# Pre-normalised graph layer: edge messages, segment sum, normalised residual update

A Trainium2 kernel in raw Bass, and a series of changes to it. Each change is traced through the code, then its result is given.

The edge loop gathers source rows with gpsimd, normalises them on the vector engine, runs the two-layer message network on the tensor and scalar engines, and stores messages with their destination to DRAM. A histogram of the sorted destinations becomes `table`, which gives every group of 256 nodes a first window of 128 message rows and a count of extra 256-row windows. The node loop normalises x, multiplies by `ws`, adds the windows into PSUM through one-hot selection matrices, then applies relu, the second normalisation and the residual. Both loops are software pipelines over rings of 8, 4 or 2 slots, and per-block semaphore counts order the engines. Extra windows pass through four slots of `win_x` and `sel_x`, which `x_used`, `s_winx` and `x_sel` hand between sp, the vector engine and the tensor engine.

## The reference

~~~python
import numpy as np
import jax
import jax.numpy as jnp
def _softmax(x, axis=-1):
    return jax.nn.softmax(x, axis=axis)
def _gelu(x):
    return jax.nn.gelu(x, approximate=True)
def _silu(x):
    return jax.nn.silu(x)
def _sigmoid(x):
    return jax.nn.sigmoid(x)
def _layernorm(x, axis=-1, eps=1e-05):
    m = jnp.mean(x, axis=axis, keepdims=True)
    v = jnp.var(x, axis=axis, keepdims=True)
    return (x - m) / jnp.sqrt(v + eps)
def _scatter_add(tgt, idx, src, axis=0):
    return tgt.at[idx].add(src)
def _segment_sum(src, seg, n):
    return jax.ops.segment_sum(src, seg, n)
kernel_name = 'mk_gnn_preln_d1_gnn_r64_f679d0'
def setup_inputs(seed: int=0):
    np.random.seed(seed)
    _w = jnp.asarray
    def _rec_inputs():
        import jax
        import jax.numpy as jnp
        _gk = jax.random.key(seed)
        x = -0.0003713 + 1 * jax.random.normal(jax.random.fold_in(_gk, 1), (100000, 128), jnp.float32)
        src = jax.random.randint(jax.random.fold_in(_gk, 2), (50000,), 0, 100000, jnp.int32)
        dst = jnp.minimum((100000 * jax.random.uniform(jax.random.fold_in(_gk, 3), (50000,)) ** 2.0).astype(jnp.int32), 99999)
        _o = jnp.argsort(dst, stable=True)
        src = src[_o]
        dst = dst[_o]
        edge_attr_16 = -5.3897e-05 + 0.999841 * jax.random.normal(jax.random.fold_in(_gk, 12), (50000, 16), jnp.float32)
        edge_type_2 = jax.random.randint(jax.random.fold_in(_gk, 13), (50000,), 0, 2, jnp.int32)
        return (x, src, dst, edge_attr_16, edge_type_2)
    x, src, dst, edge_attr_16, edge_type_2 = _rec_inputs()
    def _L0_gnn_setup():
        import jax, jax.numpy as jnp
        import numpy as np
        N = 100000
        E = 25000
        IN_DIM = 128
        EDGE_DIM = 16
        HID = 128
        MSG_IN = IN_DIM + EDGE_DIM + 2
        LN_EPS = 1e-05
        def _layernorm(x, gamma, beta):
            mu = jnp.mean(x, axis=-1, keepdims=True)
            var = jnp.mean(jnp.square(x - mu), axis=-1, keepdims=True)
            return (x - mu) * jax.lax.rsqrt(var + LN_EPS) * gamma + beta
        key = jax.random.key(seed)
        ks = jax.random.split(key, 16)
        s = 1.0 / np.sqrt(MSG_IN)
        s2 = 1.0 / np.sqrt(HID)
        s3 = 1.0 / np.sqrt(IN_DIM)
        return {'h': jax.random.normal(ks[0], (N, IN_DIM), dtype=jnp.float32), 'e_feat': jax.random.normal(ks[1], (E, EDGE_DIM), dtype=jnp.float32), 'src': jax.random.randint(ks[2], (E,), 0, N, dtype=jnp.int32), 'dst': jax.random.randint(ks[3], (E,), 0, N, dtype=jnp.int32), 'e_type': jax.random.randint(ks[4], (E,), 0, 2, dtype=jnp.int32), 'W1': jax.random.uniform(ks[5], (MSG_IN, HID), jnp.float32, -s, s), 'b1': jax.random.uniform(ks[6], (HID,), jnp.float32, -s, s), 'W2': jax.random.uniform(ks[7], (HID, HID), jnp.float32, -s2, s2), 'b2': jax.random.uniform(ks[8], (HID,), jnp.float32, -s2, s2), 'Ws': jax.random.uniform(ks[9], (IN_DIM, HID), jnp.float32, -s3, s3), 'bs': jax.random.uniform(ks[10], (HID,), jnp.float32, -s3, s3), 'gamma': jnp.ones((HID,), jnp.float32), 'beta': jnp.zeros((HID,), jnp.float32)}
    _L0_gnn_all = _L0_gnn_setup()
    _L0_gnn_in = {k: v for k, v in _L0_gnn_all.items() if k in ('W1', 'b1', 'W2', 'b2', 'Ws', 'bs', 'gamma', 'beta')}
    del _L0_gnn_all
    return {'x': x, 'src': src, 'dst': dst, 'edge_attr_16': edge_attr_16, 'edge_type_2': edge_type_2, 'L0_gnn_W1': _L0_gnn_in['W1'], 'L0_gnn_b1': _L0_gnn_in['b1'], 'L0_gnn_W2': _L0_gnn_in['W2'], 'L0_gnn_b2': _L0_gnn_in['b2'], 'L0_gnn_Ws': _L0_gnn_in['Ws'], 'L0_gnn_bs': _L0_gnn_in['bs'], 'L0_gnn_gamma': _L0_gnn_in['gamma'], 'L0_gnn_beta': _L0_gnn_in['beta']}
def reference(x, src, dst, edge_attr_16, edge_type_2, L0_gnn_W1, L0_gnn_b1, L0_gnn_W2, L0_gnn_b2, L0_gnn_Ws, L0_gnn_bs, L0_gnn_gamma, L0_gnn_beta):
    import jax
    import jax.numpy as jnp
    def _L0_gnn_ref(h, e_feat, src, dst, e_type, W1, b1, W2, b2, Ws, bs, gamma, beta):
        import jax, jax.numpy as jnp
        import numpy as np
        N = 100000
        E = 25000
        IN_DIM = 128
        EDGE_DIM = 16
        HID = 128
        MSG_IN = IN_DIM + EDGE_DIM + 2
        LN_EPS = 1e-05
        def _layernorm(x, gamma, beta):
            mu = jnp.mean(x, axis=-1, keepdims=True)
            var = jnp.mean(jnp.square(x - mu), axis=-1, keepdims=True)
            return (x - mu) * jax.lax.rsqrt(var + LN_EPS) * gamma + beta
        onehot = jax.nn.one_hot(e_type, 2, dtype=jnp.float32)
        z = jnp.concatenate([h[src], e_feat, onehot], axis=-1)
        m = jax.nn.relu(z @ W1 + b1) @ W2 + b2
        m_sum = jax.ops.segment_sum(m, dst, num_segments=N)
        out = h @ Ws + bs + m_sum
        out = jax.nn.relu(out)
        return _layernorm(out, gamma, beta)
    h = jnp.maximum(_layernorm(x, axis=-1), 0.0)
    x = x + _L0_gnn_ref(h, edge_attr_16, src, dst, edge_type_2, L0_gnn_W1, L0_gnn_b1, L0_gnn_W2, L0_gnn_b2, L0_gnn_Ws, L0_gnn_bs, L0_gnn_gamma, L0_gnn_beta)
    return x
_drawn_inputs = setup_inputs
def setup_inputs(seed=0):
    import zlib
    import numpy as np
    out = dict(_drawn_inputs(seed))
    spreads = {'L0_gnn_gamma': (1.0, 0.2), 'L0_gnn_beta': (0.0, 0.1)}
    factors = {}
    for name, (base, spread) in spreads.items():
        noise = np.random.default_rng([zlib.crc32(name.encode()), seed]).standard_normal(out[name].shape)
        drawn = base * np.exp(spread * noise) if base else spread * noise
        out[name] = jnp.asarray(drawn.astype(out[name].dtype))
    for name, factor in factors.items():
        out[name] = (out[name] * factor).astype(out[name].dtype)
    return out
~~~

## The kernel

This version passes the check below.

~~~python
from contextlib import ExitStack
import numpy as np
import concourse.bass as bass
from concourse import mybir
P = 128
D = 128
N = 100000
E = 50000
EF = 16
TYPES = 2
G = 4
BLK = G * P
EB = -(-E // BLK)
ET = EB * G
EP = EB * BLK
NB = -(-N // BLK)
NP = NB * BLK
PAIR = 2 * P
PAIRS = NP // PAIR
ROW = D + 4
DST = D
QL = 32
QH = -(-PAIRS // QL)
PAIR_BITS, QL_BITS = 8, 5
EPS = 1e-5
U = 8
R = 4
PEEL = 1
C_ID = 0
C_SLOT = C_ID + P
C_BASE = C_SLOT + PAIR
C_QL = C_BASE + PAIRS
C_TRI = C_QL + QL
C_ROWS = C_TRI + P
C_TYPE = C_ROWS + P
C_EPS = C_TYPE + 1
C_END = C_EPS + 1
assert 1 << PAIR_BITS == PAIR and 1 << QL_BITS == QL and QH <= P
class Step:
    def __init__(self, turn, slot):
        self.turn, self.slot = turn, slot
    @property
    def n(self):
        return self.turn * U + self.slot
    def back(self, k):
        return Step(self.turn + (self.slot - k) // U, (self.slot - k) % U)
    def use(self, ring):
        return self.turn * (U // ring) + self.slot // ring
    def exists(self, total):
        return not isinstance(self.turn, int) or 0 <= self.n < total
def run_blocks(eng, total, lag, step):
    turns = total // U
    for n in range(PEEL * U):
        step(Step(n // U, n % U))
    with eng.Fori(PEEL, turns) as turn:
        for slot in range(U):
            step(Step(turn, slot))
    for n in range(turns * U, total + lag):
        step(Step(n // U, n % U))
def build(nc, x, src, dst, dst_next, type_rows, ef_rows, w1, b1, w2, b2, ws, bs, gamma, beta, consts, out):
    f32, bf16, i32 = mybir.dt.float32, mybir.dt.bfloat16, mybir.dt.int32
    ALU, ACT = mybir.AluOpType, mybir.ActivationFunctionType
    AX = mybir.AxisListType
    messages = nc.dram_tensor("messages", (EP + 2 * P, ROW), f32, kind="Internal").ap()
    msg_store = messages[0:EP, :].rearrange("(p b g) r -> b p g r", p=P, g=G)
    x_rows = x.rearrange("(b q p k) d -> b p q (k d)", q=2, p=P, k=2)
    out_rows = out.rearrange("(b q p k) d -> b p q (k d)", q=2, p=P, k=2)
    ctx = ExitStack()
    with ctx:
        def sb(name, shape, dt=f32):
            return ctx.enter_context(nc.sbuf_tensor(name, shape, dt))
        def pb(name, shape, dt=f32):
            return ctx.enter_context(nc.psum_tensor(name, shape, dt))
        def sem(name):
            return ctx.enter_context(nc.semaphore(name))
        cst = sb("cst", [P, C_END])
        ident = cst[:, C_ID:C_ID + P]
        slot_of = cst[:, C_SLOT:C_SLOT + PAIR]
        tri = cst[:, C_TRI:C_TRI + P]
        w1_x = sb("w1_x", [D, D])
        w1_e = sb("w1_e", [TYPES + EF, D])
        w2_sb = sb("w2_sb", [D, D])
        ws_sb = sb("ws_sb", [D, D])
        b1_col = sb("b1_col", [D, 1])
        b2_bc = sb("b2_bc", [P, D])
        bs_bc = sb("bs_bc", [P, BLK])
        gamma_bc = sb("gamma_bc", [P, D])
        beta_bc = sb("beta_bc", [P, D])
        pick_rows = sb("pick_rows", [P, P], bf16)
        bs_parts = sb("bs_parts", [P, BLK], bf16)
        bs_hi = sb("bs_hi", [P, BLK], bf16)
        bs_rest = sb("bs_rest", [P, BLK])
        src_sb = sb("src_sb", [P, ET], i32)
        dst_sb = sb("dst_sb", [P, ET], i32)
        next_sb = sb("next_sb", [P, ET], i32)
        dst_f = sb("dst_f", [P, ET])
        next_f = sb("next_f", [P, ET])
        q_int = sb("q_int", [P, 2, ET], i32)
        q_f = sb("q_f", [P, 2, ET])
        hot_h = sb("hot_h", [P, ET, QH], bf16)
        hot_l = sb("hot_l", [P, ET, QL], bf16)
        falls = sb("falls", [P, 2])
        ones = sb("ones", [P, P])
        count = sb("count", [QH, QL])
        upto = sb("upto", [QH, QL])
        total = sb("total", [QH, 2])
        offset = sb("offset", [QH, 2])
        is_sorted = sb("is_sorted", [QH, 2])
        tab_f = sb("tab_f", [QH, QL, 2])
        tab_i = sb("tab_i", [QH, QL, 2], i32)
        table = sb("table", [1, QH * QL * 2], i32)
        pad_rows = sb("pad_rows", [P, 2, ROW])
        xg = sb("xg", [P, U, G, D])
        idx = sb("idx", [P, U, G], i32)
        ty = sb("ty", [TYPES, R, BLK], i32)
        ez = sb("ez", [TYPES + EF, R, BLK])
        msg = sb("msg", [P, R, G, ROW])
        stats = sb("stats", [P, 2, G, 6])
        moments = sb("moments", [P, R, G, 2])
        std = sb("std", [P, R, G])
        rstd = sb("rstd", [P, 2, G])
        xn = sb("xn", [P, 2, G, D])
        hT = sb("hT", [D, 2, BLK])
        tT = sb("tT", [D, 2, BLK])
        xb = sb("xb", [P, U, G, D])
        win = sb("win", [P, R, 2, ROW])
        sel = sb("sel", [P, 2, 2, PAIR])
        win_x = sb("win_x", [P, 4, 2, ROW])
        sel_x = sb("sel_x", [P, 4, 2, PAIR])
        r = sb("r", [P, R, G, D])
        stats2 = sb("stats2", [P, 2, G, 6])
        moments2 = sb("moments2", [P, R, G, 2])
        std2 = sb("std2", [P, R, G])
        rstd2 = sb("rstd2", [P, 2, G])
        y = sb("y", [P, R, G, D])
        ps_t = [pb(f"ps_t{i}", [D, BLK]) for i in range(2)]
        ps_z = [pb(f"ps_z{i}", [D, BLK]) for i in range(2)]
        ps_m = [pb(f"ps_m{i}", [P, BLK]) for i in range(2)]
        ps_q = pb("ps_q", [QH, BLK])
        s_idx = sem("src_loaded")
        s_lists = sem("dst_loaded")
        s_cst = sem("consts_loaded")
        s_w = sem("weights_loaded")
        s_gather = [sem(f"gathered{i}") for i in range(U)]
        s_ez = [sem(f"edge_feats_loaded{i}") for i in range(R)]
        s_ty = [sem(f"types_loaded{i}") for i in range(R)]
        s_mst = [sem(f"messages_stored{i}") for i in range(R)]
        s_pad = sem("pad_rows_stored")
        s_tab = sem("table_ready")
        s_x = [sem(f"x_loaded{i}") for i in range(U)]
        s_win = [sem(f"windows_loaded{i}") for i in range(R)]
        s_winx = [sem(f"extra_windows_loaded{i}") for i in range(4)]
        s_out = [sem(f"out_stored{i}") for i in range(R)]
        s_set = sem("setup_chain")
        s_passed = sem("waits_passed")
        s_fill = sem("fills_done")
        s_bias = sem("bias_parts_ready")
        s_hot = sem("one_hots_ready")
        s_hist = sem("histogram_ready")
        s_tot = sem("totals_ready")
        s_off = sem("offsets_ready")
        s_tabi = sem("table_computed")
        e_idx = sem("edge_indices")
        e_stats = sem("edge_stats")
        e_mom = sem("edge_moments")
        e_std = sem("edge_std")
        e_rstd = sem("edge_rstd")
        e_norm = sem("edge_normed")
        e_type = sem("edge_types_hot")
        e_tr = sem("edge_transposed")
        e_h = sem("edge_hT")
        e_z = sem("edge_z")
        e_t = sem("edge_tT")
        e_m = sem("edge_m")
        e_msg = sem("edge_msg")
        n_stats = sem("node_stats")
        n_mom = sem("node_moments")
        n_std = sem("node_std")
        n_rstd = sem("node_rstd")
        n_norm = sem("node_normed")
        n_tr = sem("node_transposed")
        n_h = sem("node_hT")
        n_sel = sem("node_sel")
        n_xb = sem("node_x_beta")
        n_u = sem("node_u")
        n_r = sem("node_r")
        n_stats2 = sem("node_stats2")
        n_mom2 = sem("node_moments2")
        n_std2 = sem("node_std2")
        n_rstd2 = sem("node_rstd2")
        n_cen = sem("node_centred")
        n_y = sem("node_y")
        x_sel = [sem(f"extra_sel{i}") for i in range(4)]
        x_used = [sem(f"extra_used{i}") for i in range(4)]
        def extra_slot(s, q):
            return 2 * (s.slot % 2) + q
        def wait_ahead(eng, semaphore, value):
            eng.wait_ge(semaphore, value)
            eng.sem_inc(s_passed, 1)
        def load_table(eng, s):
            row = table[0:1, bass.ds(s.n * 4, 4)]
            _, v = nc.values_load_multi_w_load_instructions(
                row, engines=[eng.engine], min_val=0, max_val=EP,
                skip_runtime_bounds_check_because="the table's entries are at most EP by its construction")
            return v
        block = ctx.enter_context(nc.Block())
        @block.sync
        def _(sp):
            sp.dma_start(src_sb[:, :], src).then_inc(s_idx, 16)
            sp.dma_start(dst_sb[:, :], dst).then_inc(s_lists, 16)
            sp.dma_start(next_sb[:, :], dst_next).then_inc(s_lists, 16)
            sp.dma_start(cst[:, :], consts).then_inc(s_cst, 16)
            sp.dma_start(w1_x[:, :], w1[0:D, :]).then_inc(s_w, 16)
            sp.dma_start(w1_e[0:TYPES, :], w1[D + EF:D + EF + TYPES, :]).then_inc(s_w, 16)
            sp.dma_start(w1_e[TYPES:TYPES + EF, :], w1[D:D + EF, :]).then_inc(s_w, 16)
            sp.dma_start(w2_sb[:, :], w2).then_inc(s_w, 16)
            sp.dma_start(b1_col[:, :], b1).then_inc(s_w, 16)
            sp.dma_start(b2_bc[:, :], b2.partition_broadcast(P)).then_inc(s_w, 16)
            sp.dma_start(ws_sb[:, :], ws).then_inc(s_w, 16)
            sp.dma_start(bs_bc[:, :], bs.partition_broadcast(P)).then_inc(s_w, 16)
            sp.dma_start(gamma_bc[:, :], gamma.partition_broadcast(P)).then_inc(s_w, 16)
            sp.dma_start(beta_bc[:, :], beta.partition_broadcast(P)).then_inc(s_w, 16)
            def edge_step(s):
                if s.exists(EB):
                    if s.back(R).exists(EB):
                        sp.wait_ge(e_z, s.back(R).n + 1)
                    sp.dma_start(ty[:, s.slot % R, :], type_rows[bass.ds(s.n, 1), :, :].rearrange("a t e -> (a t) e"))\
                      .then_inc(s_ty[s.slot % R], 16)
                    sp.dma_start(ez[TYPES:, s.slot % R, :], ef_rows[bass.ds(s.n, 1), :, :].rearrange("a t e -> (a t) e"))\
                      .then_inc(s_ez[s.slot % R], 16)
                m = s.back(3)
                if m.exists(EB):
                    sp.wait_ge(e_msg, m.n + 1)
                    sp.dma_start(msg_store[bass.ds(m.n, 1), :, :, :].rearrange("a p g r -> (a p) g r"),
                                 msg[:, m.slot % R, :, :]).then_inc(s_mst[m.slot % R], 16)
            run_blocks(sp, EB, 3, edge_step)
            sp.wait_ge(s_fill, 1)
            sp.dma_start(messages[EP:EP + 2 * P, :].rearrange("(p k) r -> p k r", k=2), pad_rows[:, :, :])\
              .then_inc(s_pad, 16)
            sp.wait_ge(s_tabi, 1)
            sp.dma_start(table[:, :].rearrange("o (a b) -> o a b", a=QH), tab_i[:, :, :].rearrange("a b c -> a (b c)"))\
              .then_inc(s_tab, 16)
            sp.wait_ge(s_tab, 16)
            sp.wait_ge(s_pad, 16)
            for i in range(R):
                sp.wait_ge(s_mst[i], 16 * len(range(i, EB, R)))
            doubles = [sp.alloc_register(f"sp_doubles{i}") for i in range(4)]
            for reg in doubles:
                sp.reg_mov(reg, 0)
            def node_step(s):
                if s.exists(NB):
                    free = s.back(U)
                    if free.exists(NB):
                        sp.wait_ge(n_y, free.n + 1)
                    sp.dma_start(xb[:, s.slot, :, :].rearrange("p (q k) d -> p q (k d)", q=2),
                                 x_rows[bass.ds(s.n, 1), :, :, :].rearrange("a p q f -> (a p) q f")).then_inc(s_x[s.slot], 16)
                    v = load_table(sp, s)
                    if s.back(R).exists(NB):
                        sp.wait_ge(n_u, s.back(R).n + 1)
                    for q in range(2):
                        sp.dma_start(win[:, s.slot % R, q, :], messages[bass.ds(v[2 * q], P), :])\
                          .then_inc(s_win[s.slot % R], 16)
                e = s.back(3)
                if e.exists(NB):
                    v = load_table(sp, e)
                    for q in range(2):
                        es = extra_slot(e, q)
                        with sp.If(v[2 * q + 1] > 0):
                            with sp.Fori(0, v[2 * q + 1]) as c:
                                sp.wait_ge(x_used[es], sp.snap(doubles[es]))
                                first = nc.s_assert_within(
                                    v[2 * q] + P + c * (2 * P), 0, EP,
                                    skip_runtime_bounds_check_because="windows past the first start before EP")
                                sp.dma_start(win_x[:, es, :, :],
                                             messages[bass.ds(first, 2 * P), :]
                                             .rearrange("(k p) r -> p k r", k=2)).then_inc(s_winx[es], 16)
                                sp.reg_add(doubles[es], doubles[es], 1)
                o = s.back(6)
                if o.exists(NB):
                    sp.wait_ge(n_y, o.n + 1)
                    sp.dma_start(out_rows[bass.ds(o.n, 1), :, :, :].rearrange("a p q f -> (a p) q f"),
                                 y[:, o.slot % R, :, :].rearrange("p (q k) d -> p q (k d)", q=2)).then_inc(s_out[o.slot % R], 16)
            run_blocks(sp, NB, 6, node_step)
            for i in range(R):
                sp.wait_ge(s_out[i], 16 * len(range(i, NB, R)))
        @block.gpsimd
        def _(pool):
            nc.gpsimd.memset(pad_rows[:, :, :], -1.0).then_inc(s_fill, 1)
            pool.wait_ge(s_idx, 16)
            def edge_step(s):
                free = s.back(U)
                if free.exists(EB):
                    pool.wait_ge(e_norm, free.n + 1)
                nc.gpsimd.tensor_copy(idx[:, s.slot, :], src_sb[:, bass.ds(s.n * G, G)]).then_inc(e_idx, 1)
                wait_ahead(pool, e_idx, s.n + 1)
                for g in range(G):
                    pool.indirect_dma_start(
                        out=xg[:, s.slot, g, :], out_offset=None, in_=x,
                        in_offset=bass.IndirectOffsetOnAxis(ap=idx[:, s.slot, g:g + 1], axis=0),
                    ).then_inc(s_gather[s.slot], 16)
            run_blocks(pool, EB, 0, edge_step)
            pool.wait_ge(s_w, 160)
            def node_step(s):
                pool.wait_ge(n_norm, s.n + 1)
                nc.gpsimd.tensor_tensor(xb[:, s.slot, :, :], xb[:, s.slot, :, :],
                                        beta_bc[:, :].unsqueeze(1).to_broadcast([P, G, D]), ALU.add).then_inc(n_xb, 1)
            run_blocks(pool, NB, 0, node_step)
        @block.scalar
        def _(act):
            act.wait_ge(s_w, 160)
            act.wait_ge(s_cst, 16)
            def standard_deviation(to, of):
                return nc.scalar.activation(to, of, ACT.Sqrt, bias=cst[:, C_EPS:C_EPS + 1])
            def edge_step(s):
                if s.exists(EB):
                    act.wait_ge(e_mom, s.n + 1)
                    standard_deviation(std[:, s.slot % R, :], moments[:, s.slot % R, :, 1]).then_inc(e_std, 1)
                h = s.back(1)
                if h.exists(EB):
                    act.wait_ge(e_tr, h.n + 1)
                    if h.back(2).exists(EB):
                        act.wait_ge(e_z, h.back(2).n + 1)
                    nc.scalar.activation(hT[:, h.slot % 2, :], ps_t[h.slot % 2][:, :], ACT.Relu).then_inc(e_h, 1)
                z = s.back(2)
                if z.exists(EB):
                    act.wait_ge(e_z, z.n + 1)
                    if z.back(2).exists(EB):
                        act.wait_ge(e_m, z.back(2).n + 1)
                    nc.scalar.activation(tT[:, z.slot % 2, :], ps_z[z.slot % 2][:, :], ACT.Relu, bias=b1_col[:, 0:1])\
                      .then_inc(e_t, 1)
            run_blocks(act, EB, 2, edge_step)
            def node_step(s):
                if s.exists(NB):
                    act.wait_ge(n_mom, s.n + 1)
                    standard_deviation(std[:, s.slot % R, :], moments[:, s.slot % R, :, 1]).then_inc(n_std, 1)
                h = s.back(1)
                if h.exists(NB):
                    act.wait_ge(n_tr, h.n + 1)
                    if h.back(2).exists(NB):
                        act.wait_ge(n_u, h.back(2).n + 1)
                    else:
                        act.wait_ge(e_z, EB)
                    nc.scalar.activation(hT[:, h.slot % 2, :], ps_t[h.slot % 2][:, :], ACT.Relu).then_inc(n_h, 1)
                f = s.back(3)
                if f.exists(NB):
                    act.wait_ge(n_mom2, f.n + 1)
                    standard_deviation(std2[:, f.slot % R, :], moments2[:, f.slot % R, :, 1]).then_inc(n_std2, 1)
                u = s.back(2)
                if u.exists(NB):
                    act.wait_ge(n_u, u.n + 1)
                    if u.back(R).exists(NB):
                        act.wait_ge(n_y, u.back(R).n + 1)
                    nc.scalar.activation(r[:, u.slot % R, :, :].rearrange("p g d -> p (g d)"), ps_m[u.slot % 2][:, :],
                                         ACT.Relu).then_inc(n_r, 1)
            run_blocks(act, NB, 3, node_step)
        @block.vector
        def _(dve):
            chain = [0]
            def link(ins):
                chain[0] += 1
                ins.then_inc(s_set, 1)
                dve.wait_ge(s_set, chain[0])
            nc.vector.memset(msg[:, :, :, :], 0.0)
            link(nc.vector.memset(ones[:, :], 1.0))
            dve.wait_ge(s_w, 160)
            dve.wait_ge(s_cst, 16)
            nc.vector.tensor_copy(pick_rows[:, :], cst[:, C_ROWS:C_ROWS + P])
            link(nc.vector.tensor_copy(bs_hi[:, :], bs_bc[:, :]))
            nc.vector.tensor_copy(bs_parts[0:32, :], bs_hi[0:32, :])
            link(nc.vector.tensor_tensor(bs_rest[:, :], bs_bc[:, :], bs_hi[:, :], ALU.subtract))
            link(nc.vector.tensor_copy(bs_hi[:, :], bs_rest[:, :]))
            nc.vector.tensor_copy(bs_parts[32:64, :], bs_hi[32:64, :])
            link(nc.vector.tensor_tensor(bs_rest[:, :], bs_rest[:, :], bs_hi[:, :], ALU.subtract))
            nc.vector.tensor_copy(bs_parts[64:96, :], bs_rest[64:96, :])
            nc.vector.tensor_copy(bs_parts[96:128, :], bs_rest[96:128, :]).then_inc(s_bias, 1)
            dve.wait_ge(s_lists, 32)
            nc.vector.tensor_scalar(q_int[:, 0, :], dst_sb[:, :], PAIR_BITS + QL_BITS, None, ALU.arith_shift_right)
            nc.vector.tensor_scalar(q_int[:, 1, :], dst_sb[:, :], PAIR_BITS, QL - 1, ALU.arith_shift_right,
                                    ALU.bitwise_and)
            nc.vector.tensor_copy(dst_f[:, :], dst_sb[:, :])
            link(nc.vector.tensor_copy(next_f[:, :], next_sb[:, :]))
            nc.vector.tensor_copy(q_f[:, :, :], q_int[:, :, :])
            link(nc.vector.tensor_tensor(next_f[:, :], next_f[:, :], dst_f[:, :], ALU.is_lt))
            nc.vector.tensor_reduce(falls[:, 0:1], next_f[:, :], axis=AX.X, op=ALU.add)
            nc.vector.tensor_reduce(falls[:, 1:2], next_f[:, :], axis=AX.X, op=ALU.add)
            for hot, k, n in ((hot_h, 0, QH), (hot_l, 1, QL)):
                last = nc.vector.tensor_tensor(hot[:, :, :], q_f[:, k, :].unsqueeze(2).to_broadcast([P, ET, n]),
                                               cst[:, C_QL:C_QL + n].unsqueeze(1).to_broadcast([P, ET, n]), ALU.is_equal)
            last.then_inc(s_hot, 1)
            def edge_step(s):
                if s.exists(EB):
                    dve.wait_ge(s_gather[s.slot], (s.turn + 1) * (16 * G))
                    for g in range(G):
                        last = nc.vector.bn_stats(stats[:, s.slot % 2, g, :], xg[:, s.slot, g, :])
                    last.then_inc(e_stats, 1)
                n = s.back(1)
                if n.exists(EB):
                    if n.back(2).exists(EB):
                        dve.wait_ge(e_tr, n.back(2).n + 1)
                    dve.wait_ge(e_std, n.n + 1)
                    nc.vector.reciprocal(rstd[:, n.slot % 2, :], std[:, n.slot % R, :]).then_inc(e_rstd, 1)
                if s.exists(EB):
                    wait_ahead(dve, e_stats, s.n + 1)
                    for g in range(G):
                        last = nc.vector.bn_aggr(moments[:, s.slot % R, g, :], stats[:, s.slot % 2, g, :])
                    last.then_inc(e_mom, 1)
                if n.exists(EB):
                    dve.wait_ge(e_rstd, n.n + 1)
                    for g in range(G):
                        last = nc.vector.tensor_scalar(xn[:, n.slot % 2, g, :], xg[:, n.slot, g, :],
                                                       moments[:, n.slot % R, g, 0:1], rstd[:, n.slot % 2, g:g + 1],
                                                       ALU.subtract, ALU.mult)
                    last.then_inc(e_norm, 1)
                    dve.wait_ge(s_ty[n.slot % R], (n.use(R) + 1) * 16)
                    if n.back(R).exists(EB):
                        dve.wait_ge(e_z, n.back(R).n + 1)
                    nc.vector.tensor_scalar(ez[0:TYPES, n.slot % R, :], ty[:, n.slot % R, :], type_id[:, 0:1], None,
                                            ALU.is_equal).then_inc(e_type, 1)
                m = s.back(4)
                if m.exists(EB):
                    dve.wait_ge(e_m, m.n + 1)
                    if m.back(R).exists(EB):
                        dve.wait_ge(s_mst[m.slot % R], m.use(R) * 16)
                    nc.vector.tensor_copy(msg[:, m.slot % R, :, DST], dst_f[:, bass.ds(m.n * G, G)])
                    nc.vector.tensor_tensor(msg[:, m.slot % R, :, 0:D],
                                            ps_m[m.slot % 2][:, :].rearrange("p (g d) -> p g d", g=G),
                                            b2_bc[:, :].unsqueeze(1).to_broadcast([P, G, D]), ALU.add).then_inc(e_msg, 1)
            type_id = cst[0:TYPES, C_TYPE:C_TYPE + 1]
            run_blocks(dve, EB, 4, edge_step)
            dve.wait_ge(s_hist, 1)
            nc.vector.tensor_copy(count[:, :], ps_q[:, 0:QL])
            link(nc.vector.tensor_scalar(is_sorted[:, :], ps_q[:, QL:QL + 2], 1.0, None, ALU.is_equal))
            link(nc.vector.tensor_tensor_scan(upto[:, :], ones[0:QH, 0:QL], count[:, :], 0.0, ALU.mult, ALU.add))
            nc.vector.tensor_copy(total[:, :], upto[:, QL - 1:QL].to_broadcast([QH, 2])).then_inc(s_tot, 1)
            dve.wait_ge(s_off, 1)
            link(nc.vector.tensor_copy(offset[:, :], ps_q[:, QL + 2:QL + 4]))
            link(nc.vector.tensor_tensor(upto[:, :], upto[:, :], count[:, :], ALU.subtract))
            nc.vector.tensor_scalar(tab_f[:, :, 0], upto[:, :], offset[:, 0:1], is_sorted[:, 0:1], ALU.add, ALU.mult)
            link(nc.vector.tensor_scalar(total[:, :], is_sorted[:, :], -float(EP), float(EP), ALU.mult, ALU.add))
            link(nc.vector.tensor_scalar(tab_f[:, :, 1], count[:, :], total[:, 0:1], float(P - 1), ALU.max, ALU.add))
            link(nc.vector.tensor_copy(tab_i[:, :, :], tab_f[:, :, :]))
            nc.vector.tensor_scalar(tab_i[:, :, 1], tab_i[:, :, 1], 8, None, ALU.arith_shift_right).then_inc(s_tabi, 1)
            dve.wait_ge(s_tab, 16)
            doubles = [dve.alloc_register(f"dve_doubles{i}") for i in range(4)]
            for reg in doubles:
                dve.reg_mov(reg, 0)
            def select(s, q, to, window):
                return nc.vector.tensor_scalar(to, slot_of, window[:, DST:DST + 1],
                                               cst[:, bass.ds(s.n * 2 + C_BASE + q, 1)], ALU.subtract, ALU.is_equal)
            def node_step(s):
                if s.exists(NB):
                    dve.wait_ge(s_x[s.slot], (s.turn + 1) * 16)
                    for g in range(G):
                        last = nc.vector.bn_stats(stats[:, s.slot % 2, g, :], xb[:, s.slot, g, :])
                    last.then_inc(n_stats, 1)
                n = s.back(1)
                if n.exists(NB):
                    if n.back(2).exists(NB):
                        dve.wait_ge(n_tr, n.back(2).n + 1)
                    else:
                        dve.wait_ge(e_tr, EB)
                    dve.wait_ge(n_std, n.n + 1)
                    nc.vector.reciprocal(rstd[:, n.slot % 2, :], std[:, n.slot % R, :]).then_inc(n_rstd, 1)
                if s.exists(NB):
                    wait_ahead(dve, n_stats, s.n + 1)
                    for g in range(G):
                        last = nc.vector.bn_aggr(moments[:, s.slot % R, g, :], stats[:, s.slot % 2, g, :])
                    last.then_inc(n_mom, 1)
                if n.exists(NB):
                    dve.wait_ge(n_rstd, n.n + 1)
                    for g in range(G):
                        last = nc.vector.tensor_scalar(xn[:, n.slot % 2, g, :], xb[:, n.slot, g, :],
                                                       moments[:, n.slot % R, g, 0:1], rstd[:, n.slot % 2, g:g + 1],
                                                       ALU.subtract, ALU.mult)
                    last.then_inc(n_norm, 1)
                f = s.back(3)
                if f.exists(NB):
                    dve.wait_ge(n_r, f.n + 1)
                    for g in range(G):
                        last = nc.vector.bn_stats(stats2[:, f.slot % 2, g, :], r[:, f.slot % R, g, :])
                    last.then_inc(n_stats2, 1)
                w = s.back(2)
                if w.exists(NB):
                    v = load_table(dve, w)
                    dve.wait_ge(s_win[w.slot % R], (w.use(R) + 1) * 32)
                    if w.back(2).exists(NB):
                        dve.wait_ge(n_u, w.back(2).n + 1)
                    for q in range(2):
                        last = select(w, q, sel[:, w.slot % 2, q, :], win[:, w.slot % R, q, :])
                    last.then_inc(n_sel, 1)
                    for q in range(2):
                        es = extra_slot(w, q)
                        with dve.If(v[2 * q + 1] > 0):
                            with dve.Fori(0, v[2 * q + 1]):
                                done = dve.snap(doubles[es])
                                dve.wait_ge(s_winx[es], (done + 1) * 16)
                                dve.wait_ge(x_used[es], done)
                                for i in range(2):
                                    last = select(w, q, sel_x[:, es, i, :], win_x[:, es, i, :])
                                last.then_inc(x_sel[es], 1)
                                dve.reg_add(doubles[es], doubles[es], 1)
                if f.exists(NB):
                    wait_ahead(dve, n_stats2, f.n + 1)
                    for g in range(G):
                        last = nc.vector.bn_aggr(moments2[:, f.slot % R, g, :], stats2[:, f.slot % 2, g, :])
                    last.then_inc(n_mom2, 1)
                o = s.back(4)
                if o.exists(NB):
                    if o.back(2).exists(NB):
                        dve.wait_ge(n_y, o.back(2).n + 1)
                    dve.wait_ge(n_std2, o.n + 1)
                    nc.vector.reciprocal(rstd2[:, o.slot % 2, :], std2[:, o.slot % R, :]).then_inc(n_rstd2, 1)
                    for g in range(G):
                        last = nc.vector.scalar_tensor_tensor(r[:, o.slot % R, g, :], r[:, o.slot % R, g, :],
                                                              moments2[:, o.slot % R, g, 0:1], gamma_bc[:, :],
                                                              ALU.subtract, ALU.mult)
                    last.then_inc(n_cen, 1)
                    dve.wait_ge(n_xb, o.n + 1)
                    if o.back(R).exists(NB):
                        dve.wait_ge(s_out[o.slot % R], o.use(R) * 16)
                    dve.wait_ge(n_rstd2, o.n + 1)
                    dve.wait_ge(n_cen, o.n + 1)
                    for g in range(G):
                        last = nc.vector.scalar_tensor_tensor(y[:, o.slot % R, g, :], r[:, o.slot % R, g, :],
                                                              rstd2[:, o.slot % 2, g:g + 1], xb[:, o.slot, g, :], ALU.mult, ALU.add)
                    last.then_inc(n_y, 1)
            run_blocks(dve, NB, 4, node_step)
        @block.tensor
        def _(pe):
            pe.wait_ge(s_hot, 1)
            HU = 4
            hist = ps_q[:, 0:QL]
            for t in range(HU):
                nc.tensor.matmul(hist, hot_h[:, t, :], hot_l[:, t, :], start=(t == 0), stop=False)
            with pe.Fori(1, ET // HU - 1) as i:
                for t in range(HU):
                    nc.tensor.matmul(hist, hot_h[:, bass.ds(i * HU + t, 1), :].rearrange("p a b -> p (a b)"),
                                     hot_l[:, bass.ds(i * HU + t, 1), :].rearrange("p a b -> p (a b)"),
                                     start=False, stop=False)
            for t in range(ET - HU, ET):
                nc.tensor.matmul(hist, hot_h[:, t, :], hot_l[:, t, :], start=False, stop=(t == ET - 1))
            nc.tensor.matmul(ps_q[:, QL:QL + 2], ones[:, 0:QH], falls[:, :], start=True, stop=True).then_inc(s_hist, 1)
            pe.wait_ge(s_w, 160)
            pe.wait_ge(s_cst, 16)
            def edge_step(s):
                if s.exists(EB):
                    pe.wait_ge(e_norm, s.n + 1)
                    if s.back(2).exists(EB):
                        pe.wait_ge(e_h, s.back(2).n + 1)
                    for g in range(G):
                        last = nc.tensor.transpose(ps_t[s.slot % 2][:, g * P:(g + 1) * P], xn[:, s.slot % 2, g, :], ident)
                    last.then_inc(e_tr, 1)
                z = s.back(1)
                if z.exists(EB):
                    pe.wait_ge(e_type, z.n + 1)
                    pe.wait_ge(s_ez[z.slot % R], (z.use(R) + 1) * 16)
                    if z.back(2).exists(EB):
                        pe.wait_ge(e_t, z.back(2).n + 1)
                    nc.tensor.matmul(ps_z[z.slot % 2][:, :], w1_e[:, :], ez[:, z.slot % R, :], start=True, stop=False)
                    pe.wait_ge(e_h, z.n + 1)
                    nc.tensor.matmul(ps_z[z.slot % 2][:, :], w1_x[:, :], hT[:, z.slot % 2, :], start=False, stop=True)\
                      .then_inc(e_z, 1)
                m = s.back(2)
                if m.exists(EB):
                    pe.wait_ge(e_t, m.n + 1)
                    if m.back(2).exists(EB):
                        pe.wait_ge(e_msg, m.back(2).n + 1)
                    for g in range(G):
                        last = nc.tensor.matmul(ps_m[m.slot % 2][:, g * D:(g + 1) * D],
                                                tT[:, m.slot % 2, g * P:(g + 1) * P], w2_sb[:, :], start=True, stop=True)
                    last.then_inc(e_m, 1)
            run_blocks(pe, EB, 2, edge_step)
            pe.wait_ge(s_tot, 1)
            nc.tensor.matmul(ps_q[:, QL + 2:QL + 4], tri[0:QH, 0:QH], total[:, :], start=True, stop=True).then_inc(s_off, 1)
            pe.wait_ge(s_bias, 1)
            pe.wait_ge(s_tab, 16)
            doubles = [pe.alloc_register(f"pe_doubles{i}") for i in range(4)]
            for reg in doubles:
                pe.reg_mov(reg, 0)
            def node_step(s):
                if s.exists(NB):
                    pe.wait_ge(n_norm, s.n + 1)
                    if s.back(2).exists(NB):
                        pe.wait_ge(n_h, s.back(2).n + 1)
                    else:
                        pe.wait_ge(e_h, EB)
                    for g in range(G):
                        last = nc.tensor.transpose(ps_t[s.slot % 2][:, g * P:(g + 1) * P], xn[:, s.slot % 2, g, :], ident)
                    last.then_inc(n_tr, 1)
                u = s.back(1)
                if u.exists(NB):
                    v = load_table(pe, u)
                    ps_u = ps_m[u.slot % 2]
                    if u.back(2).exists(NB):
                        pe.wait_ge(n_r, u.back(2).n + 1)
                    else:
                        pe.wait_ge(e_msg, EB)
                    nc.tensor.matmul(ps_u[:, :], pick_rows[:, :], bs_parts[:, :], start=True, stop=False)
                    pe.wait_ge(n_h, u.n + 1)
                    for g in range(G):
                        nc.tensor.matmul(ps_u[:, g * D:(g + 1) * D], hT[:, u.slot % 2, g * P:(g + 1) * P], ws_sb[:, :],
                                         start=False, stop=False)
                    for q in range(2):
                        es = extra_slot(u, q)
                        with pe.If(v[2 * q + 1] > 0):
                            with pe.Fori(0, v[2 * q + 1]) as c:
                                pe.wait_ge(x_sel[es], pe.snap(doubles[es]) + 1)
                                for w in range(2):
                                    for k in range(2):
                                        g = 2 * q + k
                                        last = nc.tensor.matmul(ps_u[:, g * D:(g + 1) * D],
                                                                sel_x[:, es, w, k * P:(k + 1) * P], win_x[:, es, w, 0:D],
                                                                start=False, stop=False)
                                last.then_inc(x_used[es], 1)
                                pe.reg_add(doubles[es], doubles[es], 1)
                    pe.wait_ge(n_sel, u.n + 1)
                    for q in range(2):
                        for k in range(2):
                            g = 2 * q + k
                            last = nc.tensor.matmul(ps_u[:, g * D:(g + 1) * D], sel[:, u.slot % 2, q, k * P:(k + 1) * P],
                                                    win[:, u.slot % R, q, 0:D], start=False, stop=(g == G - 1))
                    last.then_inc(n_u, 1)
            run_blocks(pe, NB, 1, node_step)
def kernel(x, src, dst, edge_attr_16, edge_type_2, L0_gnn_W1, L0_gnn_b1, L0_gnn_W2, L0_gnn_b2, L0_gnn_Ws, L0_gnn_bs,
           L0_gnn_gamma, L0_gnn_beta):
    import concourse.bacc as bacc
    from concourse.bass_utils import run_bass_kernel_spmd
    def padded(a, rows, fill=0):
        a = np.asarray(a)
        whole = np.full((rows,) + a.shape[1:], fill, a.dtype)
        whole[:len(a)] = a
        return whole
    dst_all = padded(dst, EP + 1, -1)
    types = padded(edge_type_2, EP).reshape(P, EB, G).transpose(1, 2, 0).reshape(EB, 1, BLK)
    feats = padded(edge_attr_16, EP).reshape(P, EB, G, EF).transpose(1, 3, 2, 0).reshape(EB, EF, BLK)
    consts = np.zeros((P, C_END), np.float32)
    consts[:, C_ID:C_ID + P] = np.eye(P)
    consts[:, C_SLOT:C_SLOT + PAIR] = np.arange(PAIR).reshape(P, 2).T.reshape(1, PAIR)
    consts[:, C_BASE:C_BASE + PAIRS] = -np.arange(0, NP, PAIR)
    consts[:, C_QL:C_QL + QL] = np.arange(QL)
    consts[:, C_TRI:C_TRI + P] = np.triu(np.ones((P, P)), 1)
    consts[[0, 32, 64], C_ROWS:C_ROWS + P] = 1.0
    consts[:, C_TYPE] = np.arange(P)
    consts[:, C_EPS] = EPS
    arrays = {
        "x": padded(x, NP), "src": padded(src, EP).reshape(P, ET), "dst": dst_all[:EP].reshape(P, ET),
        "dst_next": dst_all[1:].reshape(P, ET), "types": np.repeat(types, TYPES, axis=1), "feats": feats,
        "w1": L0_gnn_W1, "b1": np.asarray(L0_gnn_b1).reshape(D, 1), "w2": L0_gnn_W2, "b2": L0_gnn_b2, "ws": L0_gnn_Ws,
        "bs": np.tile(np.asarray(L0_gnn_bs), G), "gamma": L0_gnn_gamma, "beta": L0_gnn_beta, "consts": consts,
    }
    arrays = {f"in_{k}": np.ascontiguousarray(a) for k, a in arrays.items()}
    nc = bacc.Bacc("TRN2", target_bir_lowering=False, num_devices=1)
    args = [nc.dram_tensor(k, a.shape, mybir.dt.from_np(a.dtype), kind="ExternalInput").ap() for k, a in arrays.items()]
    out = nc.dram_tensor("out", (NP, D), mybir.dt.float32, kind="ExternalOutput").ap()
    build(nc, *args, out)
    result = run_bass_kernel_spmd(nc, [arrays], core_ids=[0])
    return result.results[0]["out"][:N]
~~~

## The check

Each version is built for the chip and then run in the instruction-level simulator with its race detector on. The run must end, and the outputs must be finite and agree with the reference within bounds. A version can fail by a data race (a PSUM bank conflict among them), a semaphore race, a deadlock, NaN or inf, wrong values, a read of memory that it has not written, or a refusal by the build. The simulator fills memory that was never written with NaN and refuses most reads of bytes that still belong to an earlier tile.

## Change 1, to the kernel above

~~~diff
--- before.py
+++ after.py
@@ -267,7 +267,7 @@
                         es = extra_slot(e, q)
                         with sp.If(v[2 * q + 1] > 0):
                             with sp.Fori(0, v[2 * q + 1]) as c:
-                                sp.wait_ge(x_used[es], sp.snap(doubles[es]))
+                                sp.wait_ge(x_used[es], sp.snap(doubles[es]) + 1)
                                 first = nc.s_assert_within(
                                     v[2 * q] + P + c * (2 * P), 0, EP,
                                     skip_runtime_bounds_check_because="windows past the first start before EP")
@@ -494,7 +494,7 @@
                             with dve.Fori(0, v[2 * q + 1]):
                                 done = dve.snap(doubles[es])
                                 dve.wait_ge(s_winx[es], (done + 1) * 16)
-                                dve.wait_ge(x_used[es], done)
+                                dve.wait_ge(x_used[es], done + 1)
                                 for i in range(2):
                                     last = select(w, q, sel_x[:, es, i, :], win_x[:, es, i, :])
                                 last.then_inc(x_sel[es], 1)
@@ -577,6 +577,8 @@
             doubles = [pe.alloc_register(f"pe_doubles{i}") for i in range(4)]
             for reg in doubles:
                 pe.reg_mov(reg, 0)
+            for i in range(4):
+                pe.sem_inc(x_used[i], 1)
             def node_step(s):
                 if s.exists(NB):
                     pe.wait_ge(n_norm, s.n + 1)
~~~

The change has the tensor engine add one to each x_used semaphore before the node loop and raises sp's and the vector engine's waits on them by one. Two things are to be checked: whether the first pass on every slot is released by the added sem_inc, and whether each later wait still implies that the previous pass's matmuls have finished reading win_x and sel_x.

`pe.sem_inc(x_used[i], 1)` stands behind `pe.wait_ge(s_tab, 16)` and before the first `node_step`. The tensor engine gets there on `s_tot`, `s_bias` and `s_tab`, all raised by code that precedes the node loops of the vector engine and sp, so no node block has to finish first. On pass 0 of a slot `doubles[es]` is 0, sp and the vector engine both ask for 1, and the added increment supplies it. No earlier pass has read `win_x` or `sel_x` in that slot, so this release exposes nothing.

Every pass issues four matmuls, and `last.then_inc(x_used[es], 1)` sits on the fourth. The Trainium skill's TensorE page says matmuls complete in program order, so that increment covers all four, and after p finished passes the semaphore holds 1 + p.

Before load p sp asks for p + 1, and before select p the vector engine asks for p + 1. For p = 1 that is 2, which needs pass 0's matmuls. All three engines take their trip count from `v[2 * q + 1]`, so their counters agree across blocks.

Verdict: it passes the check.

Result: the version passed the check.

## Change 2, to the kernel above

~~~diff
--- before.py
+++ after.py
@@ -314,7 +314,7 @@
             def edge_step(s):
                 if s.exists(EB):
                     act.wait_ge(e_mom, s.n + 1)
-                    standard_deviation(std[:, s.slot % R, :], moments[:, s.slot % R, :, 1]).then_inc(e_std, 1)
+                    standard_deviation(std[:, s.slot % 2, :], moments[:, s.slot % 2, :, 1]).then_inc(e_std, 1)
                 h = s.back(1)
                 if h.exists(EB):
                     act.wait_ge(e_tr, h.n + 1)
@@ -332,7 +332,7 @@
             def node_step(s):
                 if s.exists(NB):
                     act.wait_ge(n_mom, s.n + 1)
-                    standard_deviation(std[:, s.slot % R, :], moments[:, s.slot % R, :, 1]).then_inc(n_std, 1)
+                    standard_deviation(std[:, s.slot % 2, :], moments[:, s.slot % 2, :, 1]).then_inc(n_std, 1)
                 h = s.back(1)
                 if h.exists(NB):
                     act.wait_ge(n_tr, h.n + 1)
~~~

The change makes the scalar engine index std and moments by s.slot % 2 instead of s.slot % R in the edge and node loops' first standard deviation. Two things are to be checked: whether the moments slot it reads is the one bn_aggr filled for that block, and whether the std slot the vector engine's reciprocal reads is the one written for that block.

`R` is 4, and the vector engine's `bn_aggr` still writes `moments[:, s.slot % R, g, :]`. For blocks 0 and 1 the remainders by 2 and by 4 agree. For block 2 `bn_aggr` fills slot 2, while the scalar engine, released by `e_mom` at 3, reads `moments[:, 0, :, 1]`, which holds block 0's variances. That slot has been written, so this fault gives a wrong deviation and stops nothing.

The result goes to `std[:, 0, :]`. Block 0's reciprocal has already read that slot, because the vector engine waited for `e_rstd` at 1 before it issued the `bn_aggr` that brings `e_mom` to 3.

At edge step 3 the vector engine handles block 2 as `n`. It waits for `e_std` at 3, which the scalar engine's third write supplies, then runs `nc.vector.reciprocal(rstd[:, n.slot % 2, :], std[:, n.slot % R, :])` with `n.slot % R` equal to 2. The scalar engine's writes have gone to slots 0, 1 and 0, so `std[:, 2, :]` is read before anything has been stored there.

Verdict: it reads memory that it has not written, or goes out of bounds.

Result: the version read memory that it had not written, or went out of bounds.

~~~text
RuntimeError: Attempt to read data for sbuf tensor std (id: 47) accessed memory that's uninitialized
~~~

## Change 3, on top of change 1

~~~diff
--- before.py
+++ after.py
@@ -494,7 +494,7 @@
                             with dve.Fori(0, v[2 * q + 1]):
                                 done = dve.snap(doubles[es])
                                 dve.wait_ge(s_winx[es], (done + 1) * 16)
-                                dve.wait_ge(x_used[es], done + 1)
+                                dve.wait_ge(x_used[es], done)
                                 for i in range(2):
                                     last = select(w, q, sel_x[:, es, i, :], win_x[:, es, i, :])
                                 last.then_inc(x_sel[es], 1)
~~~

The change lowers the vector engine's wait on x_used[es] from done + 1 to done, leaving the tensor engine's initial sem_inc and sp's wait as they were. Two things are to be checked: whether the wait on s_winx[es] orders the sel_x writes after the previous pass's matmuls, and whether sp's wait on x_used[es] covers those same matmuls before it issues the load that s_winx[es] counts.

For pass p on a slot the vector engine first waits on `dve.wait_ge(s_winx[es], (done + 1) * 16)` with `done` equal to p. Each load into that slot of `win_x` adds 16, so loads 0 to p − 1 together bring `s_winx[es]` to 16p. The value 16(p + 1) needs the full count of load p, so the selects into `sel_x[:, es, i, :]` follow the issue of load p.

In the version it starts from, sp issues load p only behind `sp.wait_ge(x_used[es], sp.snap(doubles[es]) + 1)`, which asks for p + 1. The semaphore holds 1 from `pe.sem_inc(x_used[i], 1)` plus one for each pass whose last matmul has completed. Reaching p + 1 takes p finished passes, and pass p − 1 is the last of them. Its four matmuls are the ones that read the old `sel_x`.

The chain is matmuls of pass p − 1, `x_used` at p + 1, load p, `s_winx` at 16(p + 1), selects of pass p. The lowered wait asks for p, one less than this chain already guarantees. For p = 0 the initial increment releases load 0.

Verdict: it passes the check.

Result: the version passed the check.
